# Expert-weight loading in the attention block (DMA shape, issue point, transposed layout), and the exit of the expert block

A Trainium2 kernel in raw Bass, reviewed for correctness before it was run.

## The reference

~~~python
import numpy as np
import jax
import jax.numpy as jnp
def _softmax(x, axis=-1):
    return jax.nn.softmax(x, axis=axis)
def _gelu(x):
    return jax.nn.gelu(x, approximate=True)
def _silu(x):
    return jax.nn.silu(x)
def _sigmoid(x):
    return jax.nn.sigmoid(x)
def _layernorm(x, axis=-1, eps=1e-05):
    m = jnp.mean(x, axis=axis, keepdims=True)
    v = jnp.var(x, axis=axis, keepdims=True)
    return (x - m) / jnp.sqrt(v + eps)
def _scatter_add(tgt, idx, src, axis=0):
    return tgt.at[idx].add(src)
def _segment_sum(src, seg, n):
    return jax.ops.segment_sum(src, seg, n)
kernel_name = 'mk_adaln_d1_jaxref_r8_8ff9f5'
def setup_inputs(seed: int=0):
    np.random.seed(seed)
    _w = jnp.asarray
    def _L0_attn_setup():
        import jax, jax.numpy as jnp
        import numpy as np
        EPS_RMS = 1e-06
        EPS_GN = 1e-05
        def rms_norm(x, w, eps=EPS_RMS):
            var = jnp.mean(x * x, axis=-1, keepdims=True)
            return w * (x * jax.lax.rsqrt(var + eps))
        key = jax.random.key(seed)
        B, T, D, H, LORA, F = (4, 256, 128, 16, 64, 512)
        dk = D // H
        ks = jax.random.split(key, 20)
        s = 0.02
        def n(k, shape, scale=s):
            return jax.random.normal(k, shape, dtype=jnp.float32) * scale
        return {'x': n(ks[0], (B, T, D), 1.0), 'ln1_w': jnp.ones((D,), jnp.float32), 'mu_r': jax.random.uniform(ks[1], (D,), jnp.float32), 'mu_k': jax.random.uniform(ks[2], (D,), jnp.float32), 'mu_v': jax.random.uniform(ks[3], (D,), jnp.float32), 'mu_w': jax.random.uniform(ks[4], (D,), jnp.float32), 'mu_g': jax.random.uniform(ks[5], (D,), jnp.float32), 'Wr': n(ks[6], (D, D)), 'Wk': n(ks[7], (D, D)), 'Wv': n(ks[8], (D, D)), 'Wg': n(ks[9], (D, D)), 'Wo': n(ks[10], (D, D)), 'w0': n(ks[11], (D,), 0.5), 'wA': n(ks[12], (D, LORA)), 'wB': n(ks[13], (LORA, D)), 'u': n(ks[14], (H, dk), 0.5), 'gn_w': jnp.ones((H, dk), jnp.float32), 'gn_b': jnp.zeros((H, dk), jnp.float32), 'ln2_w': jnp.ones((D,), jnp.float32), 'ffn_w1': n(ks[15], (D, F)), 'ffn_w2': n(ks[16], (F, D))}
    _L0_attn_in = _L0_attn_setup()
    def _L0_ffn_setup():
        import jax, jax.numpy as jnp
        import numpy as np
        TOP_K = 2
        EPS = 1e-09
        key = jax.random.key(seed)
        ks = jax.random.split(key, 6)
        B, T, D, H, E = (4, 256, 128, 256, 8)
        x = jax.random.normal(ks[0], (B, T, D), dtype=jnp.float32)
        Wg = jax.random.normal(ks[1], (E, D), dtype=jnp.float32) * 0.02
        W1 = jax.random.normal(ks[2], (E, 2 * H, D), dtype=jnp.float32) * 0.02
        b1 = jax.random.normal(ks[3], (E, 2 * H), dtype=jnp.float32) * 0.02
        Wo = jax.random.normal(ks[4], (D, H), dtype=jnp.float32) * 0.02
        bo = jax.random.normal(ks[5], (D,), dtype=jnp.float32) * 0.02
        return {'x': x, 'Wg': Wg, 'W1': W1, 'b1': b1, 'Wo': Wo, 'bo': bo}
    _L0_ffn_in = _L0_ffn_setup()
    _L0_c = _w((lambda *s: np.random.randn(*s).astype(np.float32) * 0.05)(8, 128))
    _L0_wmod = _w((lambda *s: np.random.randn(*s).astype(np.float32) * 0.05)(128, 6 * 128) * 128 ** (-0.5))
    _d = {'L0_attn_x': _L0_attn_in['x'], 'L0_attn_ln1_w': _L0_attn_in['ln1_w'], 'L0_attn_mu_r': _L0_attn_in['mu_r'], 'L0_attn_mu_k': _L0_attn_in['mu_k'], 'L0_attn_mu_v': _L0_attn_in['mu_v'], 'L0_attn_mu_w': _L0_attn_in['mu_w'], 'L0_attn_mu_g': _L0_attn_in['mu_g'], 'L0_attn_Wr': _L0_attn_in['Wr'], 'L0_attn_Wk': _L0_attn_in['Wk'], 'L0_attn_Wv': _L0_attn_in['Wv'], 'L0_attn_Wg': _L0_attn_in['Wg'], 'L0_attn_Wo': _L0_attn_in['Wo'], 'L0_attn_w0': _L0_attn_in['w0'], 'L0_attn_wA': _L0_attn_in['wA'], 'L0_attn_wB': _L0_attn_in['wB'], 'L0_attn_u': _L0_attn_in['u'], 'L0_attn_gn_w': _L0_attn_in['gn_w'], 'L0_attn_gn_b': _L0_attn_in['gn_b'], 'L0_attn_ln2_w': _L0_attn_in['ln2_w'], 'L0_attn_ffn_w1': _L0_attn_in['ffn_w1'], 'L0_attn_ffn_w2': _L0_attn_in['ffn_w2'], 'L0_ffn_Wg': _L0_ffn_in['Wg'], 'L0_ffn_W1': _L0_ffn_in['W1'], 'L0_ffn_b1': _L0_ffn_in['b1'], 'L0_ffn_Wo': _L0_ffn_in['Wo'], 'L0_ffn_bo': _L0_ffn_in['bo'], 'L0_c': _L0_c, 'L0_wmod': _L0_wmod}
    _x0 = _d['L0_attn_x']
    _d['L0_attn_x'] = jax.random.normal(jax.random.fold_in(jax.random.key(seed), 1), (8, 1024, 128), dtype=_x0.dtype)
    del _x0
    return _d
def reference(L0_attn_x, L0_attn_ln1_w, L0_attn_mu_r, L0_attn_mu_k, L0_attn_mu_v, L0_attn_mu_w, L0_attn_mu_g, L0_attn_Wr, L0_attn_Wk, L0_attn_Wv, L0_attn_Wg, L0_attn_Wo, L0_attn_w0, L0_attn_wA, L0_attn_wB, L0_attn_u, L0_attn_gn_w, L0_attn_gn_b, L0_attn_ln2_w, L0_attn_ffn_w1, L0_attn_ffn_w2, L0_ffn_Wg, L0_ffn_W1, L0_ffn_b1, L0_ffn_Wo, L0_ffn_bo, L0_c, L0_wmod):
    def _L0_attn_ref(x, ln1_w, mu_r, mu_k, mu_v, mu_w, mu_g, Wr, Wk, Wv, Wg, Wo, w0, wA, wB, u, gn_w, gn_b, ln2_w, ffn_w1, ffn_w2):
        import jax, jax.numpy as jnp
        import numpy as np
        EPS_RMS = 1e-06
        EPS_GN = 1e-05
        def rms_norm(x, w, eps=EPS_RMS):
            var = jnp.mean(x * x, axis=-1, keepdims=True)
            return w * (x * jax.lax.rsqrt(var + eps))
        B, T, D = x.shape
        H, dk = u.shape
        h = rms_norm(x, ln1_w)
        xx = jnp.pad(h[:, :-1], ((0, 0), (1, 0), (0, 0))) - h
        xr = h + xx * mu_r
        xk = h + xx * mu_k
        xv = h + xx * mu_v
        xw = h + xx * mu_w
        xg = h + xx * mu_g
        r = (xr @ Wr).reshape(B, T, H, dk)
        k = (xk @ Wk).reshape(B, T, H, dk)
        v = (xv @ Wv).reshape(B, T, H, dk)
        g = jax.nn.silu(xg @ Wg)
        w = w0 + jnp.tanh(xw @ wA) @ wB
        decay = jnp.exp(-jnp.exp(w)).reshape(B, T, H, dk)
        rT = jnp.moveaxis(r, 1, 0)
        kT = jnp.moveaxis(k, 1, 0)
        vT = jnp.moveaxis(v, 1, 0)
        dT = jnp.moveaxis(decay, 1, 0)
        def step(S, inps):
            rt, kt, vt, dt = inps
            kv = kt[..., :, None] * vt[..., None, :]
            o = jnp.einsum('bhk,bhkv->bhv', rt, S + u[None, :, :, None] * kv)
            S = dt[..., None] * S + kv
            return (S, o)
        S0 = jnp.zeros((B, H, dk, dk), x.dtype)
        _, oT = jax.lax.scan(step, S0, (rT, kT, vT, dT))
        o = jnp.moveaxis(oT, 0, 1)
        mean = jnp.mean(o, axis=-1, keepdims=True)
        var = jnp.var(o, axis=-1, keepdims=True)
        o = (o - mean) * jax.lax.rsqrt(var + EPS_GN) * gn_w + gn_b
        o = (o * g.reshape(B, T, H, dk)).reshape(B, T, D)
        x = x + o @ Wo
        h2 = rms_norm(x, ln2_w)
        x = x + jax.nn.gelu(h2 @ ffn_w1, approximate=False) @ ffn_w2
        return x
    def _L0_ffn_ref(x, Wg, W1, b1, Wo, bo):
        import jax, jax.numpy as jnp
        import numpy as np
        TOP_K = 2
        EPS = 1e-09
        E = Wg.shape[0]
        gate_logits = jnp.einsum('btd,ed->bte', x, Wg)
        gate_scores = jax.nn.softmax(gate_logits, axis=-1)
        topk_val, topk_idx = jax.lax.top_k(gate_scores, TOP_K)
        topk_val = topk_val / (topk_val.sum(axis=-1, keepdims=True) + EPS)
        comb = (jax.nn.one_hot(topk_idx, E, dtype=x.dtype) * topk_val[..., None]).sum(axis=-2)
        out = jnp.zeros_like(x)
        for e in range(E):
            h = jnp.einsum('btd,hd->bth', x, W1[e]) + b1[e]
            a, b = jnp.split(h, 2, axis=-1)
            g = a * jax.nn.sigmoid(b)
            eo = jnp.einsum('bth,dh->btd', g, Wo) + bo
            out = out + eo * comb[..., e:e + 1]
        return out
    x = L0_attn_x
    mod = (_silu(L0_c) @ L0_wmod).reshape(L0_c.shape[0], 6, 1, -1)
    sa, ca, ga, sb, cb, gb = (mod[:, 0], mod[:, 1], mod[:, 2], mod[:, 3], mod[:, 4], mod[:, 5])
    ga = (2 * (ga >= 0) - 1) * jnp.maximum(jnp.abs(ga), 0.25)
    gb = (2 * (gb >= 0) - 1) * jnp.maximum(jnp.abs(gb), 0.25)
    h = _layernorm(x, axis=-1) * (1 + ca) + sa
    x = x + ga * _L0_attn_ref(h, L0_attn_ln1_w, L0_attn_mu_r, L0_attn_mu_k, L0_attn_mu_v, L0_attn_mu_w, L0_attn_mu_g, L0_attn_Wr, L0_attn_Wk, L0_attn_Wv, L0_attn_Wg, L0_attn_Wo, L0_attn_w0, L0_attn_wA, L0_attn_wB, L0_attn_u, L0_attn_gn_w, L0_attn_gn_b, L0_attn_ln2_w, L0_attn_ffn_w1, L0_attn_ffn_w2)
    h = _layernorm(x, axis=-1) * (1 + cb) + sb
    x = x + gb * _L0_ffn_ref(h, L0_ffn_Wg, L0_ffn_W1, L0_ffn_b1, L0_ffn_Wo, L0_ffn_bo)
    return x
_drawn_inputs = setup_inputs
def setup_inputs(seed=0):
    import zlib
    import numpy as np
    out = dict(_drawn_inputs(seed))
    spreads = {'L0_attn_ln1_w': (1.0, 0.6),
     'L0_attn_gn_w': (1.0, 0.6),
     'L0_attn_gn_b': (0.0, 0.8),
     'L0_attn_ln2_w': (1.0, 0.6)}
    factors = {'L0_attn_mu_r': 8.0,
     'L0_attn_mu_k': 8.0,
     'L0_attn_mu_v': 8.0,
     'L0_attn_mu_w': 8.0,
     'L0_attn_mu_g': 8.0,
     'L0_attn_Wr': 8.0,
     'L0_attn_Wk': 8.0,
     'L0_attn_Wv': 8.0,
     'L0_attn_Wg': 8.0,
     'L0_attn_Wo': 8.0,
     'L0_attn_w0': 8.0,
     'L0_attn_wA': 8.0,
     'L0_attn_wB': 8.0,
     'L0_attn_u': 8.0,
     'L0_attn_ffn_w1': 4.154,
     'L0_attn_ffn_w2': 4.09,
     'L0_ffn_Wg': 8.0,
     'L0_ffn_W1': 8.0,
     'L0_ffn_b1': 64.0,
     'L0_ffn_Wo': 8.0,
     'L0_ffn_bo': 64.0}
    for name, (base, spread) in spreads.items():
        noise = np.random.default_rng([zlib.crc32(name.encode()), seed]).standard_normal(out[name].shape)
        drawn = base * np.exp(spread * noise) if base else spread * noise
        out[name] = jnp.asarray(drawn.astype(out[name].dtype))
    for name, factor in factors.items():
        out[name] = (out[name] * factor).astype(out[name].dtype)
    return out
~~~

## The kernel before

This version passed the check below.

Parts that the change does not touch are left out, as marked.

~~~python
from contextlib import ExitStack
import numpy as np
import concourse.bass as bass
from concourse import mybir
F32 = mybir.dt.float32
F32R = mybir.dt.float32r
I32 = mybir.dt.int32
ALU = mybir.AluOpType
ACT = mybir.ActivationFunctionType
AX_X = mybir.AxisListType.X
P = 128
EPS_LN = 1e-5
EPS_RMS = 1e-6
EPS_GN = 1e-5
EPS_TOPK = 1e-9
GATE_MIN = 0.25
SKEW = 1
ID, LOW, HIGH, BOTH, TAG = range(5)
GATE, TAGS, ROW = P, 2 * P, 2 * P + TAG
PACK = 1 << 12
WHOLE = float(3 << 22)
class Signals:
    def __init__(self, nc, block, names, lists):
        self.by_name = {n: nc.alloc_semaphore(f"{block}_{n}") for n in names}
        for n, k in lists.items():
            self.by_name[n] = [nc.alloc_semaphore(f"{block}_{n}{i}") for i in range(k)]
# ... lines 27 to 32 left out
class Router:
    PEAK, FIRST, SECOND, DEN, GAIN, NEXT, TOP, CODE, FLAG, GAP = range(10)
    TWO_FOUND, CHOSEN, TAGGED, PLACED, STEPS = 7, 14, 25, 27, 30
# ... lines 36 to 116 left out
class Table:
    SIZES, ENDS, DONE, NEXT_DONE, GAPS, BEFORE, STEPPED, FULL = range(8)
    EARLY_STEPS, LATE_STEPS = 14, 20
# ... lines 120 to 183 left out
def build(nc, ins, out):
    x_in = ins["L0_attn_x"]
    B, T, D = x_in.shape
    H, DK = ins["L0_attn_u"].shape
    LORA = ins["L0_attn_wA"].shape[1]
    FF = ins["L0_attn_ffn_w1"].shape[1]
    E, H2, _ = ins["L0_ffn_W1"].shape
    HE = H2 // 2
    NT = 512
    NQ = NT // P
    TPB = T // NT
    TILES = B * TPB
    RG = 4 * NQ
    CLASSES, STRIDE = E * (E - 1) // 2, TILES * NT + P
    NF = FF // P
# ... lines 199 to 201 left out
    mods_dram = nc.dram_tensor("mods_scratch", (B, 6, D), F32, kind="Internal").ap()
    b1_dram = nc.dram_tensor("b1_scratch", (2, E * H2), F32, kind="Internal").ap()
    EARLY = TILES - 4
    pay_dram = nc.dram_tensor("tokens_scratch", (EARLY * NT, D), F32, kind="Internal").ap()
    sorted_dram = nc.dram_tensor("sorted_scratch", (CLASSES * STRIDE, ROW), F32, kind="Internal").ap()
# ... lines 207 to 210 left out
    with ExitStack() as keep:
        ident = keep.enter_context(nc.sbuf_tensor("ident", [P, P], F32))
        with nc.sbuf_tensor("h_all", [P, TILES, NQ, P], F32) as h_all:
            pass
        w_hi, w_lo = (keep.enter_context(nc.sbuf_tensor(n, [P, E, H2], F32R)) for n in ("w_hi", "w_lo"))
        assert 2 * E * H2 <= TILES * NT and H2 == NT
        logits = keep.enter_context(nc.sbuf_tensor("logits", [P, TILES * NQ, E], F32))
        expert_rank = keep.enter_context(nc.sbuf_tensor("expert_rank", [P, E], F32))
        out_w = keep.enter_context(nc.sbuf_tensor("out_w", [P, NH2, P], F32))
        tags = keep.enter_context(nc.sbuf_tensor("tags", [P, EARLY * NQ - RG, TAG], F32))
        state_rows = keep.enter_context(nc.sbuf_tensor("state_rows", [P, max(DK * (1 + T), 2 * RG * ROW)], F32))
        last_rows = state_rows[:, 0:2 * RG * ROW].rearrange("p (g c) -> p g c", c=ROW)
        dest = keep.enter_context(nc.sbuf_tensor("dest", [P, TILES * NQ], I32))
        below, ones = (keep.enter_context(nc.sbuf_tensor(n, [P, P], F32)) for n in ("below", "ones"))
        starts, codes, pair_steps = (keep.enter_context(nc.sbuf_tensor(n, [P, CLASSES], F32)) for n in ("starts", "codes", "pair_steps"))
        column = keep.enter_context(nc.sbuf_tensor("column", [P, 2], F32))
        row_table, pair_table = (keep.enter_context(nc.sbuf_tensor(n, [1, early_groups + late_groups], I32)) for n in ("row_table", "pair_table"))
        work, done = keep.enter_context(nc.sbuf_tensor("work", [P, 8, CLASSES], F32)), keep.enter_context(nc.sbuf_tensor("done", [P, 1 + CLASSES], F32))
        at = keep.enter_context(nc.sbuf_tensor("at", [P, 6], F32))
        hits, mask = (keep.enter_context(nc.sbuf_tensor(n, [P, RG, E], F32)) for n in ("hits", "mask"))
        sel, pos = (keep.enter_context(nc.sbuf_tensor(n, [P, RG, CLASSES], F32)) for n in ("sel", "pos"))
        tot, off, carry_on = (keep.enter_context(nc.sbuf_tensor(n, [P, CLASSES, 1 + RG], F32)) for n in ("tot", "off", "carry_on"))
        small, share = keep.enter_context(nc.sbuf_tensor("small", [P, 10, RG], F32)), keep.enter_context(nc.sbuf_tensor("share", [P, 2, RG], F32))
        with nc.sbuf_tensor("rs_prod", [P, 2, 4, NT], F32) as rs_prod:
            pass
        bias_all = keep.enter_context(nc.sbuf_tensor("bias_all", [P, E * H2], F32R))
# ... lines 237 to 244 left out
def attention_block(nc, ins, x_rows, mods_dram, pay_dram, sorted_dram, out_rows, b1_dram, ident, h_all, kept,
                    B, D, H, DK, LORA, NF, E, NT, NQ, TPB, TILES):
    LAST = TILES - 1
    ORDER = [0, 2, 4, 6, 1, 3, 5, 7]
    (ROW_LN1, ROW_MUR, ROW_MUK, ROW_MUV, ROW_MUW, ROW_MUG, ROW_W0, ROW_U, ROW_LN2, ROW_GNW, ROW_GNB) = range(11)
    NROWS = 11
    NMIX = ROW_MUG - ROW_MUR + 1
# ... lines 252 to 255 left out
    RG = hits.shape[1]
    CLASSES, STRIDE = sel.shape[2], TILES * NT + P
    H2 = w_hi.shape[2]
    BATCH = RG // NQ
    BATCHES, LISTED = TILES // BATCH, early // BATCH
# ... lines 261 to 263 left out
    ROUTE_LAG = BATCH + 7
    MIX_R, MIX_K, MIX_V, MIX_W, MIX_G = (row - ROW_MUR for row in (ROW_MUR, ROW_MUK, ROW_MUV, ROW_MUW, ROW_MUG))
    NOW, BEFORE = range(2)
    SPREADS, GATES = 4, 3
    B1_TILE = TILES - 10
    SA, A1, GA, SB, A2, GB = range(6)
    PITCH = state_rows.shape[1] // DK // 4 * 4
    assert PITCH >= SKEW + 1 + TPB * NT
    with ExitStack() as ctx:
        def sb(name, shape, dt=F32):
            return ctx.enter_context(nc.sbuf_tensor(name, shape, dt))
        def bank(name):
            return ctx.enter_context(nc.psum_tensor(name, [P, 512], F32))
# ... lines 277 to 295 left out
        stage = [sb(f"stage{i}", [P, 2, ROW]) for i in range(2)]
        setup = rs_prod[0:NROWS, 0].rearrange("p a n -> p (a n)")
        rows, gn_rows, gn_turned = setup[0:NROWS - 2, 0:P], setup[0:2, P:2 * P], setup[0:2, 2 * P:3 * P]
        c_rows, c_act, first_row = setup[0:B, 3 * P:4 * P], setup[0:B, 4 * P:5 * P], setup[0:B, 5 * P:6 * P]
# ... lines 300 to 336 left out
        key, decay = bank("key"), bank("decay")
        split_banks = ps_f + [ps_o, key, decay, ps_k2]
        SPLIT_BANKS = len(split_banks)
        w_full = gel + v_spread
        assert E <= len(w_full)
        s = Signals(nc, "attention", (
            "vectors_in weights_in more_in cond_in ident_zero ident_ready wpad_zero consts_ready route_consts "
            "cols_ps cols_ready selectors_part gate_ps gate_ready silu_ready cT_ps cT_ready "
            "mod_ps mod_copied mod_step mod_ready mod_stored first_mods_ps first_mods_ready setup_step weights_step mix_ready "
            "ln1_stats ln1_mv ln1_ve ln1_rstd xn1_ready h_scaled h_ready ssq1_ready rms1_ve rms1_rstd hn_ready "
            "hnT_ps hnT_ready hnlo_ready k_ps v_ps vT_ready "
            "lora_ps lora_ready w_ps expw_ready d_ready r_ps r_ready "
            "g_ps silu_set ruk_ready bonus_ps bonus_ready red_even red_odd "
            "o_ready cen_ps osq_ready var_ready sd_ready rsg_ready onorm_ready onT_ps wo_ready ogated_ready wo_ps x1_ready "
            "ssq3_ready rms2_ve rms2_rstd h2_ready h2T_ps h2T_ready h2lo_ready ffn2_ps y_ready y_gated x2_ready "
            "shift1_ready shift2_ready scan_ready rs_ready kv_ready ln2_stats ln2_mv ln2_ve ln2_rstd xn4_ready h3_scaled h3_ready h3T_ps h3T_ready logits_ps logits_ready "
            "small_ps small_ready expert_in expert_ps expert_hi expert_lo b1_ready b1_stored bias_in route_step exps_ready ranks_ps totals_ps totals_ready unlisted_ready blank_stored last_staged gates_in gates_spread last_listed tags_set out_w_in listed table_step table_ps").split(),
            {"early_in": 2, "late_in": 2, "x_loaded": 2, "xre_loaded": 2, "x2_stored": 2, "h3_stored": 2, "staged": 2, "listed": 2, "v_spread": SPREADS,
             "ffn1_ps": NF, "gelu_ready": NF})
        MAX_LAG = 11
        CONSTS, ROUTE_CONSTS = 6 + DK, 36
        BIAS_AT, CLEAR_AT = 5, 1
        TABLE_AT = early + ROUTE_LAG
        WEIGHTS_AT, FIRST_PRODUCT_AT, GATE_AT, FIRST_KEY_AT = 2, 1, 5, 1
        ROWS_AT, EXPERTS_AT = TILES + 5, TILES + 4
        GATES_AT = ROWS_AT + 1
        CH = NT // P
        VECTOR_EXPERTS = E
        def beside(t, tile, work, *args):
            if isinstance(t, int) and t == tile:
                work(*args)
        def run_pipeline(step, before):
            for it in range(TILES + MAX_LAG):
                if it in before:
                    before[it]()
                step(lambda lag: [(it - lag, (it - lag) % 2, (it - lag) // TPB)] if 0 <= it - lag <= LAST else [],
                     lambda lag: [((it - ROUTE_LAG - lag) // BATCH) for _ in range(1)
                                  if (it - ROUTE_LAG - lag) % BATCH == 0 and 0 <= (it - ROUTE_LAG - lag) // BATCH < BATCHES])
        def quarters(ap):
            return ap.rearrange("p (q d) -> p q d", q=NQ)
        def mod_row(which, batch):
            row = mods_early[:, batch % 2, which, :] if which < GA else mods_late[:, batch % 2, which - GA, :]
            return row.unsqueeze(1).broadcast_to([P, NQ, P])
        def await_row(eng, loaded, batch):
            if batch > 0:
                eng.wait_ge(loaded[batch % 2], 16 * ((batch + 1) // 2))
        block = ctx.enter_context(nc.Block(no_gpsimd_drain=True))
        @block.sync
        def _(sp):
            def load_tokens(t, p):
# ... lines 387 to 389 left out
            def load_late(b):
                sp.dma_start(mods_late[:, b % 2], mods_dram[b, GA:GB, :].unsqueeze(0).broadcast_to([P, 3, P])).then_inc(s["late_in"][b % 2], 16)
            sp.dma_start(c_rows, ins["L0_c"]).then_inc(s["cond_in"], 16)
            sp.dma_start(staged[:, 0:6, :].rearrange("p a d -> p (a d)"), ins["L0_wmod"]).then_inc(s["cond_in"], 16)
            for row, name in ((ROW_LN1, "ln1_w"), (ROW_MUR, "mu_r"), (ROW_MUK, "mu_k"), (ROW_MUV, "mu_v"),
                              (ROW_MUW, "mu_w"), (ROW_MUG, "mu_g"), (ROW_W0, "w0"), (ROW_LN2, "ln2_w")):
                sp.dma_start(rows[row:row + 1, :], ins["L0_attn_" + name].rearrange("(a d) -> a d", a=1)) \
                    .then_inc(s["vectors_in"], 16)
            sp.dma_start(rows[ROW_U:ROW_U + 1, :].rearrange("a (h k) -> a h k", h=H),
                         ins["L0_attn_u"].rearrange("(a h) k -> a h k", a=1)).then_inc(s["vectors_in"], 16)
            for i, name in enumerate(("gn_w", "gn_b")):
                sp.dma_start(gn_rows[i:i + 1, :].rearrange("a (h j) -> a h j", h=H),
                             ins["L0_attn_" + name].rearrange("(a h) j -> a h j", a=1)).then_inc(s["vectors_in"], 16)
            for tile in range(2):
                load_tokens(tile, tile)
            sp.wait_ge(s["wpad_zero"], 2)
            sp.dma_start(wa[:, 0:LORA], ins["L0_attn_wA"]).then_inc(s["weights_in"], 16)
            sp.wait_ge(s["mod_ps"], 2)
            for i, name in enumerate(("Wk", "Wv", "Wr", "Wg")):
                sp.dma_start(staged[:, i, :], ins["L0_attn_" + name]).then_inc(s["weights_in"], 16)
            sp.wait_ge(s["mod_ready"], 1)
            sp.dma_start(mods_dram, mod_rows).then_inc(s["mod_stored"], 16)
            sp.dma_start(w1_full, ins["L0_attn_ffn_w1"]).then_inc(s["weights_in"], 16)
            sp.dma_start(wb[0:LORA, :], ins["L0_attn_wB"]).then_inc(s["weights_in"], 16)
            sp.wait_ge(s["mod_stored"], 16)
            load_early(1)
            load_late(1)
            for j in range(DK):
                sp.dma_start(wo[j * H:(j + 1) * H, :],
                             ins["L0_attn_Wo"].rearrange("(h j) d -> j h d", j=DK)[j]).then_inc(s["more_in"], 16)
            sp.dma_start(w2[:], ins["L0_attn_ffn_w2"].rearrange("(c p) d -> p c d", p=P)).then_inc(s["more_in"], 16)
            sp.dma_start(gate_rows[:], ins["L0_ffn_Wg"]).then_inc(s["more_in"], 16)
            sp.dma_start(b1_raw, ins["L0_ffn_b1"]).then_inc(s["more_in"], 16)
            def store_blank():
                sp.wait_ge(s["unlisted_ready"], 2)
# ... lines 425 to 532 left out
        def _(pool):
# ... lines 534 to 563 left out
            pool.memset(carry_on[:, :, 0:1], 0.0).then_inc(s["route_consts"], 1)
            pool.iota(tags[:, :, ID:ID + 1], [[P, early * NQ - RG]], base=0, channel_multiplier=1, allow_small_or_imprecise_dtypes=True).then_inc(s["route_consts"], 1)
            pool.iota(starts[:], [[STRIDE, CLASSES]], base=P, channel_multiplier=0, allow_small_or_imprecise_dtypes=True).then_inc(s["route_consts"], 1)
            pool.iota(column[:], [[1, 2]], base=0, channel_multiplier=1, allow_small_or_imprecise_dtypes=True).then_inc(s["route_consts"], 1)
            pool.memset(unlisted[:], 0.0).then_inc(s["unlisted_ready"], 1)
            pool.wait_ge(s["unlisted_ready"], 1)
# ... lines 570 to 593 left out
            def products(idx, p):
                pool.tensor_tensor(rs_prod[:, p, idx % 4], rT[p][:], state[idx][:, p * NT:(p + 1) * NT], ALU.mult).then_inc(s["rs_ready"], 1)
            def step(tile, batch):
                for t, p, b in tile(8):
# ... lines 598 to 714 left out
            def number_last():
                pool.wait_ge(s["rs_ready"], TILES * DK)
                pool.iota(last_rows[:, :, TAGS + ID:TAGS + ID + 1], [[P, 2 * RG]], base=(early * NQ - RG) * P, channel_multiplier=1, allow_small_or_imprecise_dtypes=True).then_inc(s["tags_set"], 1)
            run_pipeline(step, {})
            for k in range(2):
# ... lines 720 to 722 left out
        def _(act):
            act.wait_ge(s["cond_in"], 32)
            act.activation(c_act, c_rows, ACT.Silu).then_inc(s["silu_ready"], 1)
            act.wait_ge(s["cT_ps"], 1)
            act.activation(c_cols[:], ps_k1[:, 0:B], ACT.Copy).then_inc(s["cT_ready"], 1)
            for i in range(2):
                act.wait_ge(s["mod_ps"], i + 1)
                act.activation(mod_rows[:, 3 * i:3 * i + 3, :].rearrange("b a d -> b (a d)"), ps_f[i][0:B, 0:3 * P],
                               ACT.Copy).then_inc(s["mod_copied"], 1)
            act.wait_ge(s["cols_ps"], 1)
            act.activation(cols[:], ps_k2[:, 0:NROWS], ACT.Copy).then_inc(s["cols_ready"], 1)
            act.wait_ge(s["consts_ready"], CONSTS)
            act.wait_ge(s["first_mods_ps"], 1)
            act.activation(mods_early[:, 0], quarters(decay[:])[:, 0:2], ACT.Copy).then_inc(s["first_mods_ready"], 1)
            act.activation(mods_late[:, 0, 0:2], quarters(decay[:])[:, 2:4], ACT.Copy).then_inc(s["first_mods_ready"], 1)
            act.activation(mods_late[:, 0, 2], ps_m[:, 0:P], ACT.Copy).then_inc(s["first_mods_ready"], 1)
            def keep_gate():
                act.wait_ge(s["gate_ps"], 1)
                act.activation(gate_w[:], ps_m[:, 0:E], ACT.Copy).then_inc(s["gate_ready"], 1)
            def sum_squares(src, room, dst, done):
                for q in range(NQ):
# ... lines 744 to 753 left out
            def step(tile, batch):
# ... lines 755 to 765 left out
                for t, p, b in tile(1):
                    after(act, s["hnT_ps"], t)
                    if p == 1:
                        act.activation(hnT_hi[1][:, 0:1], hnT_hi[0][:, NT:NT + 1], ACT.Copy)
                    act.activation(hnT_hi[p][:, 1:NT + 1], ps_f[0][:], ACT.Copy).then_inc(s["hnT_ready"], 1)
                for r in batch(1):
                    act.wait_ge(s["totals_ps"], r + 1)
                    before = starts[:] if r == 0 else off[:, :, RG:RG + 1].rearrange("p e g -> p (e g)")
                    act.activation(tot[:, :, 0:1].rearrange("p e g -> p (e g)"), before, ACT.Copy)
                    act.activation(tot[:, :, 1:1 + RG], ps_m[:, 0:RG * CLASSES].rearrange("p (g e) -> p e g", e=CLASSES), ACT.Copy) \
                        .then_inc(s["totals_ready"], 1)
                for t, p, b in tile(2):
# ... lines 778 to 791 left out
                for t, p, b in tile(1):
                    after(act, s["r_ps"], t)
                    act.activation(rT[p][:], ps_f[1][:], ACT.Copy).then_inc(s["r_ready"], 1)
                for t, p, b in tile(4):
                    after(act, s["x1_ready"], t)
                    sum_squares(h_all[:, t], h2, ssq3, s["ssq3_ready"])
                for t, p, b in tile(1):
                    after(act, s["v_ps"], t)
                    after(act, s["kv_ready"], t - 2, DK, DK)
                    act.activation(vT[p][:], ps_f[0][:], ACT.Copy).then_inc(s["vT_ready"], 1)
                for t, p, b in tile(5):
                    after(act, s["ffn1_ps"][3], t)
# ... lines 804 to 834 left out
                    act.activation(exp_w[:], ps_f[0][:], ACT.Exp, bias=cols[:, ROW_W0:ROW_W0 + 1]).then_inc(s["expw_ready"], 1)
                for r in batch(0):
                    act.wait_ge(s["route_step"], r * Router.STEPS + Router.TWO_FOUND)
                    lg = logits[:, r * RG:(r + 1) * RG, :].rearrange("p g e -> p (g e)")
                    act.activation(lg, lg, ACT.Exp)
                    act.activation(small[:, Router.GAIN, :], small[:, Router.SECOND, :], ACT.Exp).then_inc(s["exps_ready"], 1)
                for t, p, b in tile(7):
                    after(act, s["h3T_ps"], t)
                    act.activation(h3T[:], ps_m[:], ACT.Copy).then_inc(s["h3T_ready"], 1)
                    beside(t, LAST - 1, round_experts, 2, 6)
                    beside(t, LAST, round_experts, 7, E)
                for t, p, b in tile(4):
                    after(act, s["h2T_ps"], t)
                    act.activation(h2T_hi[:], ps_k2[:], ACT.Copy).then_inc(s["h2T_ready"], 1)
            def keep_small():
                act.wait_ge(s["small_ps"], 1)
                act.activation(out_w[:], ps_k1[:, 0:NH2 * P].rearrange("p (h d) -> p h d", h=NH2), ACT.Copy).then_inc(s["small_ready"], 1)
            def load_experts():
                w_dram = ins["L0_ffn_W1"].rearrange("e (c p) d -> e p c d", p=P)
                act.wait_ge(s["red_odd"], TILES)
                act.wait_ge(s["d_ready"], TILES)
                act.dma_start(out_w_rows, ins["L0_ffn_Wo"]).then_inc(s["out_w_in"], 16)
                for e in range(E):
                    act.dma_start(rs_prod[:, e // 4, e % 4].rearrange("p (c d) -> p c d", d=P), w_dram[e]).then_inc(s["expert_in"], 16)
            def spread_gates():
                act.wait_ge(s["gates_in"], 16 * 2 * BATCH // TPB)
                for i in range(2 * BATCH // TPB):
                    first = i * TPB * NQ
                    ins_ = act.activation(last_rows[:, first + 1:first + TPB * NQ, GATE:TAGS],
                                          last_rows[:, first:first + 1, GATE:TAGS].broadcast_to([P, TPB * NQ - 1, P]), ACT.Copy)
                ins_.then_inc(s["gates_spread"], 1)
            def round_experts(first, end):
                act.wait_ge(s["y_ready"], TILES)
                for e in range(first, end):
                    act.wait_ge(s["expert_ps"], e + 1)
                    act.activation(w_full[e][:], split_banks[e % SPLIT_BANKS][:], ACT.Copy)
                    act.activation(w_hi[:, e], split_banks[e % SPLIT_BANKS][:], ACT.Copy).then_inc(s["expert_hi"], 1)
            def split_bias():
                act.wait_ge(s["more_in"], 16 * (DK + 3))
                act.activation(b1_hi, b1_raw, ACT.Copy).then_inc(s["b1_ready"], 1)
                act.wait_ge(s["cols_ready"], 1)
                act.activation(wo_shift[:], wo[:], ACT.Copy, scale=cols[:, ROW_GNB:ROW_GNB + 1]).then_inc(s["wo_ready"], 1)
                act.wait_ge(s["wo_ready"], 1)
                act.activation(wo[:], wo[:], ACT.Copy, scale=cols[:, ROW_GNW:ROW_GNW + 1]).then_inc(s["wo_ready"], 1)
            run_pipeline(step, {FIRST_KEY_AT + 1: keep_gate, BIAS_AT - 2: split_bias, EXPERTS_AT: load_experts, GATES_AT: spread_gates})
            act.wait_ge(s["small_ready"], 1)
        @block.tensor
        def _(pe):
            pe.wait_ge(s["ident_ready"], 1)
            pe.wait_ge(s["silu_ready"], 1)
            pe.transpose(ps_k1[:, 0:B], c_act, ident[0:B, 0:B]).then_inc(s["cT_ps"], 1)
            pe.wait_ge(s["cT_ready"], 1)
            for i in range(2):
                pe.matmul(ps_f[i][0:B, 0:3 * P], c_cols[:], staged[:, 3 * i:3 * i + 3, :].rearrange("p a d -> p (a d)"),
                          start=True, stop=True).then_inc(s["mod_ps"], 1)
            pe.wait_ge(s["vectors_in"], 16 * NROWS)
            pe.transpose(ps_k2[:, 0:ROW_GNW], rows, ident[0:ROW_GNW, 0:ROW_GNW])
# ... lines 892 to 894 left out
            pe.wait_ge(s["consts_ready"], CONSTS)
            pe.matmul(decay[:], first_row, mod_rows[:, 0:4, :].rearrange("b a d -> b (a d)"), start=True, stop=True)
            pe.matmul(ps_m[:, 0:P], first_row, mod_rows[:, 4, :], start=True, stop=True).then_inc(s["first_mods_ps"], 1)
            pe.wait_ge(s["first_mods_ready"], 3)
            pe.wait_ge(s["mod_copied"], 2)
# ... lines 900 to 913 left out
            def reduce_heads(p, half, done):
                for quad in range(4):
                    mm = pe.matmul(ps_o[32 * quad:32 * quad + 32, :], reduce_w[:, half, :], rs_prod[:, p, quad],
                                   start=(half == 0), stop=(half == 1))
                mm.then_inc(done, 1)
            def ffn1(c):
                dst = ps_k2 if c % 2 == 0 else ps_m
                cs = slice(c * P, (c + 1) * P)
                pe.matmul(dst[:], w1_hi[:, cs], h2T_hi[:], start=True, stop=False)
                pe.matmul(dst[:], w1_hi[:, cs], h2T_lo[:], start=False, stop=False)
                pe.matmul(dst[:], w1_lo[:, cs], h2T_hi[:], start=False, stop=True).then_inc(s["ffn1_ps"][c], 1)
            def mixed(dst, m, p, done):
                for a, cols_of in ((NOW, slice(1, NT + 1)), (BEFORE, slice(0, NT))):
# ... lines 927 to 930 left out
            def project(dst, w, src, done):
                pe.matmul(dst[:], w[:], src[:], start=True, stop=True).then_inc(done, 1)
            def step(tile, batch):
                for t, p, b in tile(3):
                    after(pe, s["rs_ready"], t, DK, 4)
                    reduce_heads(p, 0, s["red_even"])
                for t, p, b in tile(6):
# ... lines 938 to 944 left out
                    beside(t, LAST, turn_small)
                    beside(t, LAST, turn_experts, 0, SPLIT_BANKS)
                for t, p, b in tile(2):
                    after(pe, s["lora_ready"], t)
# ... lines 949 to 978 left out
                for t, p, b in tile(8):
                    after(pe, s["h3T_ready"], t)
                    for q in range(NQ):
                        mm = pe.matmul(ps_m[:, q * E:(q + 1) * E], h3T[:, q * P:(q + 1) * P], gate_w[:], start=True, stop=True)
                    mm.then_inc(s["logits_ps"], 1)
                for t, p, b in tile(2):
# ... lines 985 to 988 left out
                for r in batch(1):
                    pe.wait_ge(s["logits_ready"], min((r + 1) * BATCH + 1, TILES))
                    pe.wait_ge(s["route_step"], r * Router.STEPS + Router.CHOSEN)
                    pe.matmul(ps_m[:, 0:RG * CLASSES], ones[:], sel[:].rearrange("p g e -> p (g e)"), start=True, stop=True).then_inc(s["totals_ps"], 1)
                for t, p, b in tile(5):
                    after(pe, s["h2T_ready"], t)
# ... lines 995 to 999 left out
                for t, p, b in tile(4):
# ... lines 1001 to 1003 left out
                    for q in range(NQ):
                        pe.matmul(ps_k1[:, q * P:(q + 1) * P], gate[t % GATES][:, q * P:(q + 1) * P], wo_shift[:], start=True, stop=False)
                        mm = pe.matmul(ps_k1[:, q * P:(q + 1) * P], o_gated[:, q * P:(q + 1) * P], wo[:], start=False, stop=True)
                    mm.then_inc(s["wo_ps"], 1)
                for t, p, b in tile(5):
# ... lines 1009 to 1027 left out
                for t, p, b in tile(3):
                    after(pe, s["o_ready"], t)
                    for q in range(NQ):
                        mm = pe.matmul(ps_k1[:, q * P:(q + 1) * P], o_sum[:, q * P:(q + 1) * P], center_w[:], start=True, stop=True)
                    mm.then_inc(s["cen_ps"], 1)
                for t, p, b in tile(1):
                    after(pe, s["hnT_ready"], t)
                    after(pe, s["hnlo_ready"], t)
                    after(pe, s["r_ready"], t)
                    mixed(ps_f[1], MIX_W, p, s["lora_ps"])
                for r in batch(1):
                    pe.wait_ge(s["totals_ready"], r + 1)
                    after(pe, s["gelu_ready"][3], min(r * BATCH + ROUTE_LAG - 4, LAST))
                    pe.matmul(ps_m[:, 0:RG * CLASSES], below[:], sel[:].rearrange("p g e -> p (g e)"), start=True, stop=True).then_inc(s["ranks_ps"], 1)
            def turn_small():
                pe.wait_ge(s["x1_ready"], TILES)
                pe.wait_ge(s["out_w_in"], 16)
                for h in range(NH2):
                    mm = pe.transpose(ps_k1[:, h * P:(h + 1) * P], out_w_rows[:, h * P:(h + 1) * P], ident[:])
                mm.then_inc(s["small_ps"], 1)
            def turn_experts(first, end):
                pe.wait_ge(s["expert_in"], 16 * E)
                for e in range(first, end):
                    if split_banks[e % SPLIT_BANKS] is ps_k2:
                        pe.wait_ge(s["y_ready"], TILES)
                    if e >= SPLIT_BANKS:
                        pe.wait_ge(s["expert_hi"], e - SPLIT_BANKS + 1)
                    for c in range(CH):
                        mm = pe.transpose(split_banks[e % SPLIT_BANKS][:, c * P:(c + 1) * P], rs_prod[:, e // 4, e % 4, c * P:(c + 1) * P], ident[:])
                    mm.then_inc(s["expert_ps"], 1)
            run_pipeline(step, {FIRST_PRODUCT_AT: await_weights, GATE_AT: await_gate})
            pe.wait_ge(s["logits_ready"], TILES)
            pe.wait_ge(s["table_step"], Table.EARLY_STEPS + Table.LATE_STEPS)
            for i, c in enumerate((0, 1, 4, 3)):
                pe.transpose(ps_m[0:1, i * P:(i + 1) * P], at[:, c:c + 1], ident[:])
            pe.matmul(ps_k1[:, 0:P], at[:, 5:6].broadcast_to([P, P]), ident[:], start=True, stop=True).then_inc(s["table_ps"], 1)
        @block.vector
        def _(dve):
            dve.wait_ge(s["ident_ready"], 1)
            dve.wait_ge(s["consts_ready"], CONSTS)
# ... lines 1068 to 1094 left out
            def prepare_weights():
# ... lines 1096 to 1103 left out
                for a in (NOW, BEFORE):
                    for m, raw, by_head in ((MIX_K, staged[:, 0], False), (MIX_V, staged[:, 1], True), (MIX_R, staged[:, 2], False),
                                            (MIX_G, staged[:, 3], True), (MIX_W, wa[:], False)):
                        dst = mix_full[:, a, m]
                        if by_head:
# ... lines 1109 to 1374 left out
            def experts_rest():
                for e in range(VECTOR_EXPERTS):
                    dve.wait_ge(s["expert_hi"], e + 1)
                    dve.wait_ge(s["x2_ready"], E + e + 1)
                    dve.tensor_tensor(w_lo[:, e], w_full[e][:], w_hi[:, e].bitcast(F32), ALU.subtract).then_inc(s["expert_lo"], 1)
            run_pipeline(step, {WEIGHTS_AT: prepare_weights, BIAS_AT: split_bias, TABLE_AT: early_table})
            late_table()
# ... lines 1382 to 1388 left out
def expert_block(nc, ins, out_rows, sorted_dram, ident, kept,
                 B, D, E, HE, NH2, NT, NQ, TPB, TILES):
    (w_hi, w_lo, out_w, logits, expert_rank, tags, state_rows, last_rows, dest, below, ones, starts, codes, pair_steps, column, row_table, pair_table,
     work, done, at, hits, mask, sel, pos, tot, off, carry_on, small, share, rs_prod, bias_all, early_groups, late_groups, early) = kept
    left_out = work[:].rearrange("p a e -> p (a e)")[:, 0:late_groups]
    H2 = 2 * HE
    RG = hits.shape[1]
    CLASSES, STRIDE = sel.shape[2], TILES * NT + P
    GROUPS = early_groups + late_groups
    PAIRS, EARLY_PAIRS = (GROUPS + 1) // 2, early_groups // 2
    LOADS, RESULTS = 6, 4
    LATE_BATCH = early * NQ
    with ExitStack() as ctx:
        def sb(name, shape, dt=F32):
            return ctx.enter_context(nc.sbuf_tensor(name, shape, dt))
        def bank(name):
            return ctx.enter_context(nc.psum_tensor(name, [P, 512], F32))
# ... lines 1406 to 1412 left out
        gT = [sb(f"gT{i}", [P, NH2, 2 * P]) for i in range(2)]
        index = [sb(f"index{i}", [P, 2], I32) for i in range(RESULTS)]
        res = [sb(f"res{i}", [P, 2, P]) for i in range(RESULTS)]
        ps_t = [bank(f"ps_t{i}") for i in range(2)]
        ps_a, ps_b = ([bank(f"ps_{n}{i}") for i in range(2)] for n in ("a", "b"))
        ps_n, ps_y = bank("ps_n"), bank("ps_y")
        s = Signals(nc, "experts", (
            "small_in parts_set xT_ps xT_hi_ready xT_lo_ready a_ps b_ps sig_a_ready sig_b_ready half_ready glu_a glu_b glu_ready "
            "gT_ps gT_ready y_ps biased res_ready listed").split(),
            {"x_in": LOADS, "stored": RESULTS})
        def members(k):
            return min(2, GROUPS - 2 * k)
        def count_to(k, ring):
            return sum(members(j) for j in range(k % ring, k + 1, ring))
        def slot(j):
            return 2 * (j // 2 % LOADS) + j % 2
        def share_of(j, which):
            return xg[:, slot(j), TAGS + which:TAGS + which + 1]
        block = ctx.enter_context(nc.Block())
        @block.sync
        def _(sp):
            def load_group(j):
                k = j // 2
                if k >= LOADS and j % 2 == 0:
                    sp.wait_ge(s["stored"][(k - LOADS) % RESULTS], 16 * count_to(k - LOADS, RESULTS))
                row = sp.value_load(row_table[0:1, j:j + 1], min_val=0, max_val=CLASSES * STRIDE - P)
                sp.dma_start(xg[:, slot(j), :], sorted_dram[bass.ds(row, P), :]).then_inc(s["x_in"][k % LOADS], 16)
            for j in range(2 * LOADS):
                load_group(j)
                if j == 1:
                    sp.dma_start(out_b[:], ins["L0_ffn_bo"].unsqueeze(0).broadcast_to([P, P])).then_inc(s["small_in"], 16)
            for j in range(2 * LOADS, GROUPS):
                if j == early_groups:
                    sp.wait_ge(s["listed"], 16 * RG)
                load_group(j)
        @block.tensor
        def _(pe):
            def turn(k):
# ... lines 1451 to 1457 left out
            def expert(dst, first, k, i, done_):
                cols_of = slice(i * P, (i + 1) * P)
                w_first, w_rest, bias = (w[:, bass.ds(first, H2)] for w in (w_hi[:].rearrange("p e h -> p (e h)"), w_lo[:].rearrange("p e h -> p (e h)"), bias_all))
                pe.matmul(dst[:], parts[:], bias, start=True, stop=False)
                pe.matmul(dst[:], xT_hi[k % 2][:, cols_of], w_first, start=False, stop=False)
                pe.matmul(dst[:], xT_hi[k % 2][:, cols_of], w_rest, start=False, stop=False)
                pe.matmul(dst[:], xT_lo[k % 2][:, cols_of], w_first, start=False, stop=True).then_inc(done_, 1)
            def group(k, i):
                j = 2 * k + i
# ... lines 1467 to 1504 left out
            project(PAIRS - 1)
        @block.scalar
        def _(act):
            def round_pair(k):
                n = members(k)
                act.wait_ge(s["xT_ps"], k + 1)
                if k >= 2:
                    act.wait_ge(s["b_ps"], 2 * (k - 1))
                act.activation(xT_hi[k % 2][:, 0:n * P], ps_t[k % 2][:, 0:n * P], ACT.Copy).then_inc(s["xT_hi_ready"], 1)
            def gates(j):
                act.wait_ge(s["a_ps"], j + 1)
# ... lines 1516 to 1520 left out
            def keep_glu(k):
                n = members(k)
                act.wait_ge(s["gT_ps"], k + 1)
                if k >= 2:
                    act.wait_ge(s["y_ps"], k - 1)
                act.activation(gT[k % 2][:, :, 0:n * P], ps_n[:].rearrange("p (h c) -> p h c", h=NH2)[:, :, 0:n * P], ACT.Copy).then_inc(s["gT_ready"], 1)
            round_pair(0)
            for k in range(PAIRS):
# ... lines 1529 to 1624 left out
_INS = ["L0_attn_x", "L0_attn_ln1_w", "L0_attn_mu_r", "L0_attn_mu_k", "L0_attn_mu_v", "L0_attn_mu_w", "L0_attn_mu_g",
# ... lines 1626 to 1628 left out
def kernel(**inputs):
# ... lines 1630 to 1633 left out
    for name in _INS:
        a = np.ascontiguousarray(inputs[name])
        arrays[f"in_{name}"] = a
        args[name] = nc.dram_tensor(f"in_{name}", a.shape, mybir.dt.from_np(a.dtype), kind="ExternalInput").ap()
    shape = inputs["L0_attn_x"].shape
    out = nc.dram_tensor("out_0", shape, F32, kind="ExternalOutput").ap()
# ... lines 1640 to 1643 left out
~~~

## The change

The eight per-expert loads of `L0_ffn_W1` become two large DMAs in which each partition reads four adjacent weight rows, so every descriptor moves 2 KiB instead of 512 bytes. The PE transposes stay as they are, and the ScalarE copies out of PSUM restore the natural column order by reading the bank through a permuted view. The load is issued one pipeline step earlier so that it lies further under the last tiles. The expert block also leaves out the GPSIMD drain at its exit, as the attention block already does.

~~~diff
--- before.py
+++ after.py
@@ -357,9 +357,9 @@
         CONSTS, ROUTE_CONSTS = 6 + DK, 36
         BIAS_AT, CLEAR_AT = 5, 1
         TABLE_AT = early + ROUTE_LAG
         WEIGHTS_AT, FIRST_PRODUCT_AT, GATE_AT, FIRST_KEY_AT = 2, 1, 5, 1
-        ROWS_AT, EXPERTS_AT = TILES + 5, TILES + 4
+        ROWS_AT, EXPERTS_AT = TILES + 5, TILES + 3
         GATES_AT = ROWS_AT + 1
         CH = NT // P
         VECTOR_EXPERTS = E
         def beside(t, tile, work, *args):
@@ -849,14 +849,14 @@
             def keep_small():
                 act.wait_ge(s["small_ps"], 1)
                 act.activation(out_w[:], ps_k1[:, 0:NH2 * P].rearrange("p (h d) -> p h d", h=NH2), ACT.Copy).then_inc(s["small_ready"], 1)
             def load_experts():
-                w_dram = ins["L0_ffn_W1"].rearrange("e (c p) d -> e p c d", p=P)
+                w_dram = ins["L0_ffn_W1"].rearrange("e (p c) d -> p e (c d)", c=CH)
                 act.wait_ge(s["red_odd"], TILES)
                 act.wait_ge(s["d_ready"], TILES)
                 act.dma_start(out_w_rows, ins["L0_ffn_Wo"]).then_inc(s["out_w_in"], 16)
-                for e in range(E):
-                    act.dma_start(rs_prod[:, e // 4, e % 4].rearrange("p (c d) -> p c d", d=P), w_dram[e]).then_inc(s["expert_in"], 16)
+                for i in range(2):
+                    act.dma_start(rs_prod[:, i], w_dram[:, i * E // 2:(i + 1) * E // 2]).then_inc(s["expert_in"], 16)
             def spread_gates():
                 act.wait_ge(s["gates_in"], 16 * 2 * BATCH // TPB)
                 for i in range(2 * BATCH // TPB):
                     first = i * TPB * NQ
@@ -866,10 +866,11 @@
             def round_experts(first, end):
                 act.wait_ge(s["y_ready"], TILES)
                 for e in range(first, end):
                     act.wait_ge(s["expert_ps"], e + 1)
-                    act.activation(w_full[e][:], split_banks[e % SPLIT_BANKS][:], ACT.Copy)
-                    act.activation(w_hi[:, e], split_banks[e % SPLIT_BANKS][:], ACT.Copy).then_inc(s["expert_hi"], 1)
+                    turned = split_banks[e % SPLIT_BANKS][:].rearrange("q (c p) -> q p c", c=CH)
+                    act.activation(w_full[e][:].rearrange("q (p c) -> q p c", c=CH), turned, ACT.Copy)
+                    act.activation(w_hi[:, e].rearrange("q (p c) -> q p c", c=CH), turned, ACT.Copy).then_inc(s["expert_hi"], 1)
             def split_bias():
                 act.wait_ge(s["more_in"], 16 * (DK + 3))
                 act.activation(b1_hi, b1_raw, ACT.Copy).then_inc(s["b1_ready"], 1)
                 act.wait_ge(s["cols_ready"], 1)
@@ -1045,9 +1046,9 @@
                 for h in range(NH2):
                     mm = pe.transpose(ps_k1[:, h * P:(h + 1) * P], out_w_rows[:, h * P:(h + 1) * P], ident[:])
                 mm.then_inc(s["small_ps"], 1)
             def turn_experts(first, end):
-                pe.wait_ge(s["expert_in"], 16 * E)
+                pe.wait_ge(s["expert_in"], 16 * 2)
                 for e in range(first, end):
                     if split_banks[e % SPLIT_BANKS] is ps_k2:
                         pe.wait_ge(s["y_ready"], TILES)
                     if e >= SPLIT_BANKS:
@@ -1427,9 +1428,9 @@
         def slot(j):
             return 2 * (j // 2 % LOADS) + j % 2
         def share_of(j, which):
             return xg[:, slot(j), TAGS + which:TAGS + which + 1]
-        block = ctx.enter_context(nc.Block())
+        block = ctx.enter_context(nc.Block(no_gpsimd_drain=True))
         @block.sync
         def _(sp):
             def load_group(j):
                 k = j // 2
~~~

## The check

The check is the build for the chip, then a run in the instruction-level simulator with its race detector on. The run must end, and the outputs must be finite and agree with the reference within bounds. The ways it can end:

A. it passes
B. a data race: two accesses to the same memory (SBUF, PSUM or DRAM) that nothing orders, a PSUM bank conflict among them
C. a semaphore race: a wait that different increments can meet, or an increment or clear that is not ordered with a wait and can change what the wait sees
D. deadlock or hang: instructions wait on each other for ever, whether the build finds the cycle, the simulator stops, or the run times out
E. NaN or inf turns up in an output or on the way
F. wrong values: finite, but they differ from the reference by more than the check allows
G. a read of memory that was never written or still holds another tile's data, or an access out of bounds
H. the build refuses the kernel: no space, an operand or instruction that the hardware rules do not allow, or a check of the builder such as low-precision accumulation
I. the chip stops the program with an error

## The review, before the run

**Layout.** This is the likeliest place for wrong values.
- With `CH` = 4, `"e (p c) d -> p e (c d)"` puts W1[e, 4p+c, d] at `rs_prod[p, e//4, e%4, c*128+d]`.
- `turn_experts` transposes chunk c into bank columns c*128..c*128+127, so bank[d, c*128+p] = W1[e, 4p+c, d].
- `turned` views the bank as `"q (c p) -> q p c"`, and the destination is viewed as `"q (p c) -> q p c"`. Column 4p+c therefore receives W1[e, 4p+c, d], which is natural order.
- `w_full[e]` and `w_hi[:, e]` use the same view, so the subtraction for `w_lo` still pairs equal elements. The bias columns and the a/b split keep their order.

**Shapes.** `i * E // 2` gives 0:4 and 4:8. Both sides of each DMA are [128, 4, 512], and c and d merge because their strides are 128 and 1. The strided PSUM read has the same form as the existing `"p (g e) -> p e g"` copy into `tot`. It may be slower, but it is legal.

**Semaphore counts.** `expert_in` now receives 2 × 16 = 32, and PE waits for `16 * 2`. Both DMAs share one semaphore. The Trainium skill's DMA page warns that partial counts on a shared semaphore prove nothing, but this wait is for the full total. No other wait on `expert_in` is shown. One left at `16 * E` in an omitted line would hang.

**Overwriting `rs_prod`.** The DMAs follow `act.wait_ge(s["red_odd"], TILES)`. `red_odd` rises once per tile, on the last matmul of the second half, so 16 means that PE has read every product. PE waited on `rs_ready` for those products, so the product writes are ordered too. The early `setup` views of `rs_prod` are long dead. `bias_all` is allocated over the same bytes. Its load is in omitted lines and needs to follow the expert transposes, which the change does not move.

**Overwriting `out_w_rows`.** The `d_ready` wait for all 16 tiles is kept, so this does not depend on which step issues it.

**Earlier issue, deadlock.** TILES = 16, so ACT now blocks before step 19 instead of step 20.
- `red_odd` of tile 15 must come before `cen_ps` of tile 15, which PE issues at lag 3 (step 18) after `o_ready`.
- ACT has finished step 18 by then. At step 19 it has only lags of 4 and above left, and its lag-4 work on tile 15 depends on that reduction anyway.
- The routing exponentials of batch 2 also fall in step 19 (ROUTE_LAG 11 + 8). They now sit behind this wait, but nothing visible on the path to `red_odd` of tile 15 needs them.

**Earlier issue, lost ordering.** PE's wait on `expert_in` used to imply that ACT had finished step 19; now it implies only step 18. The banks reused by `split_banks` are `ps_f`, `ps_o`, `key`, `decay` and `ps_k2`.
- The visible ACT reads of `ps_f` are in early lags, finished by step 18 for tile 15.
- `turn_small` waits for `x1_ready` at TILES ahead of the transposes, which covers the DVE consumers of the scan and output banks.
- `ps_k2`, still in use at lags 4 to 7, has its own `y_ready` wait.
- ACT's step-19 reads fall on `ps_k2` and, as far as the code shows, `ps_m`, and the last is not in the list.

**Round-trip buffers.** `w_full` and `w_hi` are still written after `y_ready` at TILES and `expert_ps`. DVE still waits for `expert_hi` and for `x2_ready` at E+e+1. Bank reuse for e ≥ `SPLIT_BANKS` still waits for `expert_hi`.

**Block exit.** The drain option is already used in the attention block. No later block reuses memory. The last stores need their own wait on `stored`; that wait is not shown.

**Numerics.** The same values are rounded and split, so nothing moves.

Least trusted: the move of `EXPERTS_AT`, because an omitted cross-engine dependency could have relied on ACT having passed step 19.

Chances: A 82%, B 6%, C 1%, D 4%, E 1%, F 2%, G 1%, H 2%, I 1%.

Forecast: A

## The result

The version passed the check. It also gave the right result on a Trainium2 chip.

## An earlier try

An earlier version of this change deadlocked:

~~~text
DeadlockException: Deadlock detected!
simulate(): machine quiescent with 5 timeline(s) still parked — deadlock:
  core 0 I-1942: parked on SemWait { wait: SyncWait { sync_type: semaphore, id: 215, ant_name: Some("attention_gates_spread"), wait_mode: sem_ge_imm, wait_value: Some(1), wait_reg: None }, receive_overhead_ns: 8 }
  core 0 I-7414: parked on SemWait { wait: SyncWait { sync_type: semaphore, id: 97, ant_name: Some("barrier_Pool_Activation_PE_DVE_SP_release"), wait_mode: sem_ge_imm, wait_value: Some(1), wait_reg: None }, receive_overhead_ns: 4 }
  core 0 I-7416: parked on SemWait { wait: SyncWait { sync_type: semaphore, id: 97, ant_name: Some("barrier_Pool_Activation_PE_DVE_SP_release"), wait_mode: sem_ge_imm, wait_value: Some(1), wait_reg: None }, receive_overhead_ns: 12 }
  core 0 I-7418: parked on SemWait { wait: SyncWait { sync_type: semaphore, id: 97, ant_name: Some("barrier_Pool_Activation_PE_DVE_SP_release"), wait_mode: sem_ge_imm, wait_value: Some(1), wait_reg: None }, receive_overhead_ns: 11 }
[cut]
~~~

From that version to this one:

~~~diff
--- before.py
+++ after.py
@@ -353,18 +353,19 @@
             "small_ps small_ready expert_in expert_ps expert_hi expert_lo b1_ready b1_stored bias_in route_step exps_ready ranks_ps totals_ps totals_ready unlisted_ready blank_stored last_staged gates_in gates_spread last_listed tags_set out_w_in listed table_step table_ps").split(),
             {"early_in": 2, "late_in": 2, "x_loaded": 2, "xre_loaded": 2, "x2_stored": 2, "h3_stored": 2, "staged": 2, "listed": 2, "v_spread": SPREADS,
              "ffn1_ps": NF, "gelu_ready": NF})
         MAX_LAG = 11
         CONSTS, ROUTE_CONSTS = 6 + DK, 36
         BIAS_AT, CLEAR_AT = 5, 1
         TABLE_AT = early + ROUTE_LAG
         WEIGHTS_AT, FIRST_PRODUCT_AT, GATE_AT, FIRST_KEY_AT = 2, 1, 5, 1
         ROWS_AT, EXPERTS_AT = TILES + 5, TILES + 3
+        GATES_AT = ROWS_AT + 1
         CH = NT // P
         VECTOR_EXPERTS = E
         def beside(t, tile, work, *args):
             if isinstance(t, int) and t == tile:
                 work(*args)
         def run_pipeline(step, before):
             for it in range(TILES + MAX_LAG):
                 if it in before:
                     before[it]()
@@ -870,19 +871,19 @@
                     act.activation(w_full[e][:].rearrange("q (p c) -> q p c", c=CH), turned, ACT.Copy)
                     act.activation(w_hi[:, e].rearrange("q (p c) -> q p c", c=CH), turned, ACT.Copy).then_inc(s["expert_hi"], 1)
             def split_bias():
                 act.wait_ge(s["more_in"], 16 * (DK + 3))
                 act.activation(b1_hi, b1_raw, ACT.Copy).then_inc(s["b1_ready"], 1)
                 act.wait_ge(s["cols_ready"], 1)
                 act.activation(wo_shift[:], wo[:], ACT.Copy, scale=cols[:, ROW_GNB:ROW_GNB + 1]).then_inc(s["wo_ready"], 1)
                 act.wait_ge(s["wo_ready"], 1)
                 act.activation(wo[:], wo[:], ACT.Copy, scale=cols[:, ROW_GNW:ROW_GNW + 1]).then_inc(s["wo_ready"], 1)
-            run_pipeline(step, {FIRST_KEY_AT + 1: keep_gate, BIAS_AT - 2: split_bias, EXPERTS_AT: load_experts})
+            run_pipeline(step, {FIRST_KEY_AT + 1: keep_gate, BIAS_AT - 2: split_bias, EXPERTS_AT: load_experts, GATES_AT: spread_gates})
             act.wait_ge(s["small_ready"], 1)
         @block.tensor
         def _(pe):
             pe.wait_ge(s["ident_ready"], 1)
             pe.wait_ge(s["silu_ready"], 1)
             pe.transpose(ps_k1[:, 0:B], c_act, ident[0:B, 0:B]).then_inc(s["cT_ps"], 1)
             pe.wait_ge(s["cT_ready"], 1)
             for i in range(2):
                 pe.matmul(ps_f[i][0:B, 0:3 * P], c_cols[:], staged[:, 3 * i:3 * i + 3, :].rearrange("p a d -> p (a d)"),
~~~

## Which parts matter

Each of these was run through the same check:

- the change without its part at lines 857 to 858 (from `for e in range(E):`) of the kernel before: was refused by the build ("AssertionError: in_.size() = 4096, out.size() = 65536 in_.shape = (8, 512), out.shape = (128, 4, 128) /   line 722, in attention_block: @block.scalar /   line 880, in _: run_pipeline(step, {FIRST_KEY_AT + 1: keep_gate, BIAS_AT - 2: split_bias, EXPERTS_AT: load_experts, GATES_AT: spread_gates})")
- the change without its part at lines 870 to 871 (from `act.activation(w_full[e][:], split_banks[e % SPLIT_BANKS][:], ACT.Copy`) of the kernel before: gave wrong values ("output 0 (8, 1024, 128): relative error 9.587e-02 (under 2e-2 is asked for); farthest at (2, 916, 13): -7.671064376831055 for -12.604022026062012")
- the change without its part at lines 1049 to 1049 (from `pe.wait_ge(s["expert_in"], 16 * E)`) of the kernel before: deadlocked ("DeadlockException: Deadlock detected! / simulate(): machine quiescent with 43 timeline(s) still parked — deadlock: /   core 0 I-1935: parked on SemWait { wait: SyncWait { sync_type: semaphore, id: 190, ant_name: Some("attention_xn4_ready"), wait_mode: sem_ge_imm, wait_value: Some(16), wait_reg: None }, receive_overhead_ns: 8 }")

## Why

**What the run decides.** The version passed and gave the right result on a Trainium2 chip. Three runs with a part left out show which pieces had to move together; the earlier try failed for a separate reason.

**Layout.** `"e (p c) d -> p e (c d)"` puts rows 4p to 4p+3 of each expert in partition p. After the unchanged transposes, PSUM column c·128+p holds row 4p+c.

ScalarE undoes this by reading through `"q (c p) -> q p c"` and writing through `"q (p c) -> q p c"`, so row 4p+c lands in column 4p+c. The expert matmuls and the bias keep natural order, as does the split of the 512 columns into two halves.

With the old plain copies and the new load, column 1 would hold row 4. That run was finite but gave "relative error 9.587e-02 (under 2e-2 is asked for)". `w_full[e]` and `w_hi[:, e]` both use `turned`, so the subtraction that forms `w_lo` pairs equal elements. Permuting only one of the two was not run.

**Shapes.** `w_dram` now has the partition first, [128, 8, 512]. The two slices are 0:4 and 4:8, and `rs_prod[:, i]` is [128, 4, 512] each time. With the old loop kept, `w_dram[e]` indexes the partition dimension and yields (8, 512), 4096 elements against 65536. The build refused it.

**Semaphore count.** Two DMAs give `expert_in` 2 × 16 = 32, and `turn_experts` waits for `16 * 2`. With the old `16 * E` = 128 the total can never be met, and that run deadlocked.

PE would stop at the head of `turn_experts`, before any transpose of an expert. The one printed timeline waits for `attention_xn4_ready` at 16. The code that leads from PE's stop to that wait is not shown, so this link is inferred from the change alone.

**Reuse of `rs_prod`.** `act.wait_ge(s["red_odd"], TILES)` stands before the DMAs. `reduce_heads` increments its `done` semaphore on the last of four matmuls, once per call, so 16 on `red_odd` covers the last reads by PE, provided that it is passed for the second half of every tile; that call is not shown. PE's reads of the first half waited on `rs_ready`, which orders those writes before them; the wait before the second half is not shown. Leaving this wait out was not run.

**Issue one step earlier.** `EXPERTS_AT` is 19 instead of 20, with TILES = 16. ACT may now block on `red_odd` and `d_ready` before its step 19. The passing run shows that neither wait closes a cycle. The detector raised nothing about the transposes into `split_banks`, so no lost ordering showed in that run. The change with only this line put back was not run, nor was an earlier place than 19.

**Earlier try.** That version had the new load and the same `EXPERTS_AT`, but its ACT `run_pipeline` dictionary had no entry for `spread_gates`. The only shown increment of `gates_spread` is inside that function, on its last activation. With no entry the function was not called, so the count stayed at 0.

The printed waiter, I-1942, wants `attention_gates_spread` at 1; its code line and engine are not shown. Three further printed timelines sit at the barrier release over all five engines. No instruction held the semaphore back: its producer was absent. Restoring `GATES_AT` and the entry is the only difference printed between that try and this version. The deadlock therefore had nothing to do with the DMA change.

**Block exit.** `no_gpsimd_drain=True` on the expert block passed together with the rest. It was not run alone, and the final wait on `stored` is not shown. The evidence shows only that the drain was not needed for a right result here.

**Not settled.** Which lines order the `bias_all` load after the expert transposes is not shown, nor is any gain in speed.

## On a chip

A simulator pass leaves open how the partial completions of the two DMAs that share `expert_in` interleave on a chip. The Trainium skill's page "DMA: Bandwidth & Descriptors" says that only the full count means all data has landed; the code waits for the full 32, and the one chip run shown was right.

## The review in hindsight

The forecast of A was right. Three steps carried it, and the runs with a part left out bear each one out: the column algebra ("Column 4p+c therefore receives W1[e, 4p+c, d]"), the shape check, and "2 × 16 = 32" for `expert_in` against `16 * 2`.

One step is looser than it reads. "PE's wait on `expert_in` used to imply that ACT had finished step 19" takes program order for completion. A DMA issued by ACT shows that earlier ACT instructions were dispatched. The Trainium skill's PSUM page makes that distinction for sequencer instructions, though not for DMA issue by name. The review leans on this for the `ps_f` reads ("finished by step 18"); for other banks it cites `x1_ready` and `y_ready`, and for bank reuse at e ≥ `SPLIT_BANKS` it cites `expert_hi`.

The place called least trusted, the move of `EXPERTS_AT`, held. No run with a part left out isolates it.

## What to carry to other kernels

When a load's layout changes, follow one element through load, transpose and copy out, because a missing inverse permutation can give finite, wrong values, as it did here. When the number of DMAs on a semaphore changes, recount every wait on it: here 32 against 128 deadlocked. When call-site tables are edited, check that each function holding the only increment of a semaphore is still called, since one dropped entry leaves its waiter parked for ever.
